# Software-pipelining the edge-message MLP of the last layer across PE, ACT, DVE and Pool

A Trainium2 kernel in raw Bass, reviewed for correctness before it was run.

## The reference

~~~python
import numpy as np
import jax
import jax.numpy as jnp
def _softmax(x, axis=-1):
    return jax.nn.softmax(x, axis=axis)
def _gelu(x):
    return jax.nn.gelu(x, approximate=True)
def _silu(x):
    return jax.nn.silu(x)
def _sigmoid(x):
    return jax.nn.sigmoid(x)
def _layernorm(x, axis=-1, eps=1e-05):
    m = jnp.mean(x, axis=axis, keepdims=True)
    v = jnp.var(x, axis=axis, keepdims=True)
    return (x - m) / jnp.sqrt(v + eps)
def _scatter_add(tgt, idx, src, axis=0):
    return tgt.at[idx].add(src)
def _segment_sum(src, seg, n):
    return jax.ops.segment_sum(src, seg, n)
kernel_name = 'mk_gnn_resnorm_d4_gnn_r32_e9d445'
def setup_inputs(seed: int=0):
    np.random.seed(seed)
    _w = jnp.asarray
    def _rec_inputs():
        import jax
        import jax.numpy as jnp
        _gk = jax.random.key(seed)
        x = -0.000202 + 1 * jax.random.normal(jax.random.fold_in(_gk, 1), (50000, 128), jnp.float32)
        src = jax.random.randint(jax.random.fold_in(_gk, 2), (25000,), 0, 50000, jnp.int32)
        dst = jnp.minimum((50000 * jax.random.uniform(jax.random.fold_in(_gk, 3), (25000,)) ** 2.0).astype(jnp.int32), 49999)
        _o = jnp.argsort(dst, stable=True)
        src = src[_o]
        dst = dst[_o]
        edge_attr_64 = 0.000167468 + 1.0002 * jax.random.normal(jax.random.fold_in(_gk, 12), (25000, 64), jnp.float32)
        edge_weight = jax.random.uniform(jax.random.fold_in(_gk, 14), (25000,), jnp.float32, 0.0, 1)
        return (x, src, dst, edge_attr_64, edge_weight)
    x, src, dst, edge_attr_64, edge_weight = _rec_inputs()
    def _L0_gnn_setup():
        import jax, jax.numpy as jnp
        import numpy as np
        N = 50000
        DEG = 16
        E = N * DEG
        IN_FEATS = 128
        HEADS = 8
        OUT_FEATS = 16
        key = jax.random.key(seed)
        k1, k2, k3, k4, k5, k6 = jax.random.split(key, 6)
        h = jax.random.normal(k1, (N, IN_FEATS), dtype=jnp.float32)
        edge_weight = jax.random.uniform(k2, (E,), dtype=jnp.float32)
        src = jax.random.randint(k3, (E,), 0, N, dtype=jnp.int32)
        dst = jnp.repeat(jnp.arange(N, dtype=jnp.int32), DEG)
        W_fc = jax.random.normal(k4, (HEADS * OUT_FEATS, IN_FEATS), dtype=jnp.float32) * (1.0 / np.sqrt(IN_FEATS))
        w_attn = jax.random.normal(k5, (OUT_FEATS,), dtype=jnp.float32) * (1.0 / np.sqrt(OUT_FEATS))
        bias = jax.random.normal(k6, (HEADS * OUT_FEATS,), dtype=jnp.float32) * 0.02
        return {'h': h, 'edge_weight': edge_weight, 'src': src, 'dst': dst, 'W_fc': W_fc, 'w_attn': w_attn, 'bias': bias}
    _L0_gnn_all = _L0_gnn_setup()
    _L0_gnn_in = {k: v for k, v in _L0_gnn_all.items() if k in ('W_fc', 'w_attn', 'bias')}
    del _L0_gnn_all
    def _L1_gnn_setup():
        import jax, jax.numpy as jnp
        import numpy as np
        N_NODES = 50000
        N_EDGES = 25000
        IN_DIM = 128
        OUT_DIM = 128
        NUM_HEADS = 8
        HEAD_DIM = OUT_DIM // NUM_HEADS
        LN_EPS = 1e-05
        key = jax.random.key(seed)
        ks = jax.random.split(key, 8)
        def xavier(k, shape, fan_in, fan_out):
            a = float(np.sqrt(6.0 / (fan_in + fan_out)))
            return jax.random.uniform(k, shape, jnp.float32, -a, a)
        x = jax.random.normal(ks[0], (N_NODES, IN_DIM), jnp.float32)
        edge_index = jax.random.randint(ks[1], (2, N_EDGES), 0, N_NODES, jnp.int32)
        W_src = xavier(ks[2], (IN_DIM, OUT_DIM), IN_DIM, OUT_DIM)
        W_dst = xavier(ks[3], (IN_DIM, OUT_DIM), IN_DIM, OUT_DIM)
        attn = xavier(ks[4], (NUM_HEADS, HEAD_DIM), HEAD_DIM, NUM_HEADS)
        W_out = xavier(ks[5], (OUT_DIM, OUT_DIM), OUT_DIM, OUT_DIM)
        b_out = jnp.zeros((OUT_DIM,), jnp.float32)
        gamma = jnp.ones((OUT_DIM,), jnp.float32)
        beta = jnp.zeros((OUT_DIM,), jnp.float32)
        return {'x': x, 'edge_index': edge_index, 'W_src': W_src, 'W_dst': W_dst, 'attn': attn, 'W_out': W_out, 'b_out': b_out, 'gamma': gamma, 'beta': beta}
    _L1_gnn_all = _L1_gnn_setup()
    _L1_gnn_in = {k: v for k, v in _L1_gnn_all.items() if k in ('W_src', 'W_dst', 'attn', 'W_out', 'b_out', 'gamma', 'beta')}
    del _L1_gnn_all
    def _L2_gnn_setup():
        import jax, jax.numpy as jnp
        import numpy as np
        NEG_SLOPE = 0.2
        EPS = 1e-16
        N_NODES = 3125
        N_EDGES = 50000
        CHANNELS = 128
        M_LAYERS = 3
        def _gat_conv(x, src, dst, W, a_src, a_dst, b, n_nodes):
            h = x @ W
            s = h @ a_src
            d = h @ a_dst
            e = s[src] + d[dst]
            e = jnp.where(e > 0, e, NEG_SLOPE * e)
            e_max = jax.ops.segment_max(e, dst, num_segments=n_nodes)
            e_max = jnp.where(jnp.isfinite(e_max), e_max, 0.0)
            w = jnp.exp(e - e_max[dst])
            denom = jax.ops.segment_sum(w, dst, num_segments=n_nodes)
            alpha = w / (denom[dst] + EPS)
            out = jax.ops.segment_sum(alpha[:, None] * h[src], dst, num_segments=n_nodes)
            return out + b
        key = jax.random.key(seed)
        k1, k2, k3, k4, k5 = jax.random.split(key, 5)
        x = jax.random.normal(k1, (N_NODES, CHANNELS), dtype=jnp.float32)
        edge_index = jax.random.randint(k2, (2, N_EDGES), 0, N_NODES, dtype=jnp.int64)
        Ws = jax.random.normal(k3, (M_LAYERS, CHANNELS, CHANNELS), dtype=jnp.float32) / np.sqrt(CHANNELS)
        att_src = jax.random.normal(k4, (M_LAYERS, CHANNELS), dtype=jnp.float32) / np.sqrt(CHANNELS)
        att_dst = jax.random.normal(k5, (M_LAYERS, CHANNELS), dtype=jnp.float32) / np.sqrt(CHANNELS)
        bias = jnp.zeros((M_LAYERS, CHANNELS), dtype=jnp.float32)
        return {'x': x, 'edge_index': edge_index, 'Ws': Ws, 'att_src': att_src, 'att_dst': att_dst, 'bias': bias}
    _L2_gnn_all = _L2_gnn_setup()
    _L2_gnn_in = {k: v for k, v in _L2_gnn_all.items() if k in ('Ws', 'att_src', 'att_dst', 'bias')}
    del _L2_gnn_all
    def _L3_gnn_setup():
        import jax, jax.numpy as jnp
        import numpy as np
        N_NODES = 3125
        NODE_DIM = 128
        EDGE_DIM = 64
        HIDDEN_DIM = 256
        N_EDGES = 20000
        key = jax.random.key(seed)
        k1, k2, k3, k4, k5, k6, k7 = jax.random.split(key, 7)
        x = jax.random.normal(k1, (N_NODES, NODE_DIM), dtype=jnp.float32)
        edge_index = jax.random.randint(k2, (2, N_EDGES), 0, N_NODES, dtype=jnp.int64)
        edge_attr = jax.random.normal(k3, (N_EDGES, EDGE_DIM), dtype=jnp.float32)
        in_dim = 2 * NODE_DIM + EDGE_DIM
        lim1 = 1.0 / np.sqrt(in_dim)
        lim2 = 1.0 / np.sqrt(HIDDEN_DIM)
        W1 = jax.random.uniform(k4, (in_dim, HIDDEN_DIM), minval=-lim1, maxval=lim1, dtype=jnp.float32)
        b1 = jax.random.uniform(k5, (HIDDEN_DIM,), minval=-lim1, maxval=lim1, dtype=jnp.float32)
        W2 = jax.random.uniform(k6, (HIDDEN_DIM, NODE_DIM), minval=-lim2, maxval=lim2, dtype=jnp.float32)
        b2 = jax.random.uniform(k7, (NODE_DIM,), minval=-lim2, maxval=lim2, dtype=jnp.float32)
        return {'x': x, 'edge_index': edge_index, 'edge_attr': edge_attr, 'W1': W1, 'b1': b1, 'W2': W2, 'b2': b2}
    _L3_gnn_all = _L3_gnn_setup()
    _L3_gnn_in = {k: v for k, v in _L3_gnn_all.items() if k in ('W1', 'b1', 'W2', 'b2')}
    del _L3_gnn_all
    return {'x': x, 'src': src, 'dst': dst, 'edge_attr_64': edge_attr_64, 'edge_weight': edge_weight, 'L0_gnn_W_fc': _L0_gnn_in['W_fc'], 'L0_gnn_w_attn': _L0_gnn_in['w_attn'], 'L0_gnn_bias': _L0_gnn_in['bias'], 'L1_gnn_W_src': _L1_gnn_in['W_src'], 'L1_gnn_W_dst': _L1_gnn_in['W_dst'], 'L1_gnn_attn': _L1_gnn_in['attn'], 'L1_gnn_W_out': _L1_gnn_in['W_out'], 'L1_gnn_b_out': _L1_gnn_in['b_out'], 'L1_gnn_gamma': _L1_gnn_in['gamma'], 'L1_gnn_beta': _L1_gnn_in['beta'], 'L2_gnn_Ws': _L2_gnn_in['Ws'], 'L2_gnn_att_src': _L2_gnn_in['att_src'], 'L2_gnn_att_dst': _L2_gnn_in['att_dst'], 'L2_gnn_bias': _L2_gnn_in['bias'], 'L3_gnn_W1': _L3_gnn_in['W1'], 'L3_gnn_b1': _L3_gnn_in['b1'], 'L3_gnn_W2': _L3_gnn_in['W2'], 'L3_gnn_b2': _L3_gnn_in['b2']}
def reference(x, src, dst, edge_attr_64, edge_weight, L0_gnn_W_fc, L0_gnn_w_attn, L0_gnn_bias, L1_gnn_W_src, L1_gnn_W_dst, L1_gnn_attn, L1_gnn_W_out, L1_gnn_b_out, L1_gnn_gamma, L1_gnn_beta, L2_gnn_Ws, L2_gnn_att_src, L2_gnn_att_dst, L2_gnn_bias, L3_gnn_W1, L3_gnn_b1, L3_gnn_W2, L3_gnn_b2):
    import jax
    import jax.numpy as jnp
    def _L0_gnn_ref(h, edge_weight, src, dst, W_fc, w_attn, bias):
        import jax, jax.numpy as jnp
        import numpy as np
        N = 50000
        DEG = 16
        E = N * DEG
        IN_FEATS = 128
        HEADS = 8
        OUT_FEATS = 16
        n = h.shape[0]
        hp = (h @ W_fc.T).reshape(n, HEADS, OUT_FEATS)
        score = jnp.einsum('ehf,f->eh', hp[src] + hp[dst], w_attn)
        e = jax.nn.leaky_relu(score + jnp.log1p(edge_weight)[:, None])
        m = jax.ops.segment_max(e, dst, num_segments=n)
        ex = jnp.exp(e - m[dst])
        denom = jax.ops.segment_sum(ex, dst, num_segments=n)
        alpha = ex / denom[dst]
        out = jax.ops.segment_sum(alpha[..., None] * hp[src], dst, num_segments=n)
        return out.reshape(n, HEADS * OUT_FEATS) + bias
    def _L1_gnn_ref(x, edge_index, W_src, W_dst, attn, W_out, b_out, gamma, beta):
        import jax, jax.numpy as jnp
        import numpy as np
        N_NODES = 50000
        N_EDGES = 25000
        IN_DIM = 128
        OUT_DIM = 128
        NUM_HEADS = 8
        HEAD_DIM = OUT_DIM // NUM_HEADS
        LN_EPS = 1e-05
        N = x.shape[0]
        H, D = attn.shape
        src, dst = (edge_index[0], edge_index[1])
        h_src = (x @ W_src).reshape(N, H, D)
        h_dst = (x @ W_dst).reshape(N, H, D)
        h_src_e = h_src[src]
        e = jax.nn.leaky_relu(h_src_e + h_dst[dst], 0.2)
        s = jnp.einsum('ehd,hd->eh', e, attn)
        m = jax.ops.segment_max(s, dst, num_segments=N)
        exp = jnp.exp(s - m[dst])
        denom = jax.ops.segment_sum(exp, dst, num_segments=N)
        alpha = exp / (denom[dst] + 1e-08)
        msg = (h_src_e * alpha[..., None]).reshape(-1, H * D)
        out = jax.ops.segment_sum(msg, dst, num_segments=N)
        out = out @ W_out + b_out
        out = out + x
        mu = jnp.mean(out, axis=-1, keepdims=True)
        var = jnp.var(out, axis=-1, keepdims=True)
        out = (out - mu) * jax.lax.rsqrt(var + LN_EPS) * gamma + beta
        return out
    def _L2_gnn_ref(x, edge_index, Ws, att_src, att_dst, bias):
        import jax, jax.numpy as jnp
        import numpy as np
        NEG_SLOPE = 0.2
        EPS = 1e-16
        N_NODES = 3125
        N_EDGES = 50000
        CHANNELS = 128
        M_LAYERS = 3
        def _gat_conv(x, src, dst, W, a_src, a_dst, b, n_nodes):
            h = x @ W
            s = h @ a_src
            d = h @ a_dst
            e = s[src] + d[dst]
            e = jnp.where(e > 0, e, NEG_SLOPE * e)
            e_max = jax.ops.segment_max(e, dst, num_segments=n_nodes)
            e_max = jnp.where(jnp.isfinite(e_max), e_max, 0.0)
            w = jnp.exp(e - e_max[dst])
            denom = jax.ops.segment_sum(w, dst, num_segments=n_nodes)
            alpha = w / (denom[dst] + EPS)
            out = jax.ops.segment_sum(alpha[:, None] * h[src], dst, num_segments=n_nodes)
            return out + b
        n = x.shape[0]
        loop = jnp.arange(n, dtype=edge_index.dtype)
        src = jnp.concatenate([edge_index[0], loop])
        dst = jnp.concatenate([edge_index[1], loop])
        for m in range(Ws.shape[0]):
            x = x + jax.nn.sigmoid(_gat_conv(x, src, dst, Ws[m], att_src[m], att_dst[m], bias[m], n))
        return x
    def _L3_gnn_ref(x, edge_index, edge_attr, W1, b1, W2, b2):
        import jax, jax.numpy as jnp
        import numpy as np
        N_NODES = 3125
        NODE_DIM = 128
        EDGE_DIM = 64
        HIDDEN_DIM = 256
        N_EDGES = 20000
        row = edge_index[0]
        col = edge_index[1]
        msg = jnp.concatenate([x[row], x[col], edge_attr], axis=-1)
        h = jax.nn.relu(msg @ W1 + b1)
        msg_out = h @ W2 + b2
        out = jax.ops.segment_sum(msg_out, row, num_segments=x.shape[0])
        return out
    edge_index = jnp.stack([src, dst])
    x = _layernorm(x + _L0_gnn_ref(x, edge_weight, src, dst, L0_gnn_W_fc, L0_gnn_w_attn, L0_gnn_bias), axis=-1)
    x = _layernorm(x + _L1_gnn_ref(x, edge_index, L1_gnn_W_src, L1_gnn_W_dst, L1_gnn_attn, L1_gnn_W_out, L1_gnn_b_out, L1_gnn_gamma, L1_gnn_beta), axis=-1)
    x = _layernorm(x + _L2_gnn_ref(x, edge_index, L2_gnn_Ws, L2_gnn_att_src, L2_gnn_att_dst, L2_gnn_bias), axis=-1)
    x = _layernorm(x + _L3_gnn_ref(x, edge_index, edge_attr_64, L3_gnn_W1, L3_gnn_b1, L3_gnn_W2, L3_gnn_b2), axis=-1)
    return x
_drawn_inputs = setup_inputs
def setup_inputs(seed=0):
    import zlib
    import numpy as np
    out = dict(_drawn_inputs(seed))
    spreads = {'L1_gnn_b_out': (0.0, 0.1),
     'L1_gnn_gamma': (1.0, 0.2),
     'L1_gnn_beta': (0.0, 0.1),
     'L2_gnn_bias': (0.0, 0.437)}
    factors = {'edge_weight': 3.761,
     'L1_gnn_W_dst': 3.457,
     'L2_gnn_att_dst': 23.356,
     'L3_gnn_b1': 5.477,
     'L0_gnn_bias': 2.67}
    for name, (base, spread) in spreads.items():
        noise = np.random.default_rng([zlib.crc32(name.encode()), seed]).standard_normal(out[name].shape)
        drawn = base * np.exp(spread * noise) if base else spread * noise
        out[name] = jnp.asarray(drawn.astype(out[name].dtype))
    for name, factor in factors.items():
        out[name] = (out[name] * factor).astype(out[name].dtype)
    return out
~~~

## The kernel before

This version passed the check below.

Parts that the change does not touch are left out, as marked.

~~~python
import concourse.bass as bass
from concourse import mybir
from contextlib import ExitStack
fp32 = mybir.dt.float32
i32 = mybir.dt.int32
bf16 = mybir.dt.bfloat16
ALU = mybir.AluOpType
ACT = mybir.ActivationFunctionType
AX = mybir.AxisListType
P = 128
N_NODES = 50000
N_EDGES = 25000
D = 128
HEADS = 8
HD = D // HEADS
J = -(-N_EDGES // P)
SLOTS = P * J
ET = 4
EG = J // ET
NT = 8
NGRP = -(-N_NODES // (P * NT))
NPAD = NGRP * P * NT
TAIL = (N_NODES - (NGRP - 1) * P * NT) // NT
EXT = D + 2
ROWS = SLOTS + N_NODES
SKIP = 60000
BIG = 1.0e38
LN_EPS = 1e-5
SCAN = HEADS + D
SPREAD = EG * (ET + 1) - 1
assert EG == NGRP and EG % 2 == 1
PAIRS = EG // 2
# ... lines 33 to 54 left out
def hold(eng, sem, value):
# ... lines 56 to 58 left out
    if not isinstance(value, int):
        eng.nop(nofuse=True)
def back(g):
    return g * -1 + (EG - 1)
def skewed(eng, parts, n=2):
    top = max(lag for _, lag in parts)
    start = -(-(top + n) // n) * n
# ... lines 66 to 78 left out
    for s in range(EG - 1, EG + top):
        one(s)
def groups(eng, body):
    body(0, 0, 0, True)
    body(1, 1, 0, True)
# ... lines 84 to 87 left out
def build(nc, x, src, dst, ew, ea, w0t, w_attn, bias0, w_src, w_dst, attn, w_out, b_out, gamma, beta,
          w2, a_src, a_dst, b2, w31, b31, w32, b32, out):
    ctx = ExitStack()
    with ctx:
        def sb(name, shape, dt=fp32):
            return ctx.enter_context(nc.sbuf_tensor(name, shape, dt))
        def sem(name):
            return ctx.enter_context(nc.semaphore(name))
        def two(name):
            return [sem(f"{name}{b}") for b in range(2)]
        def dram(name, shape, dt=fp32):
            return nc.dram_tensor(name, shape, dt, kind="Internal").ap()
# ... lines 100 to 157 left out
        H = sb("H", [P, J, EXT])
        S = sb("S", [P, HEADS, J])
        F = sb("F", [P, HEADS, J])
        B = sb("B", [P, HEADS, J])
# ... lines 162 to 171 left out
        bufb = sb("bufb", [P, 2, NT, D])
        bufc = sb("bufc", [P, NT, D])
        bufd = sb("bufd", [P, NT, D])
        bufT = sb("bufT", [P, 2, NT, D])
        trow = sb("trow", [P, 3, NT, EXT])
        gbuf = sb("gbuf", [P, 2, ET, EXT])
        av = bufb[:, 0, 0:6, :].rearrange("p (m t) f -> p m t f", m=3)
        w0a = bufd[:, 2, :]
        eab = trow[:, 0:2, :, :].rearrange("p b r e -> p b (r e)")[:, :, 0:ET * 64].rearrange(
            "p b (j f) -> p b j f", f=64)
        eaT = trow[0:64, 2, :, :].rearrange("p r e -> p (r e)")[:, 0:ET * P]
        srep = bufd[:, ET:2 * ET, :]
        cnt = sb("cnt", [P, ET])
        idf = sb("idf", [P, ET])
        idx_add = sb("idx_add", [P, 2, ET], i32)
        real = sb("real", [P, J])
        spare = sb("spare", [P, 1])
        spare_i = sb("spare_i", [P, 1], i32)
        st = sb("st", [P, 4, NT, 6])
        mvs = sb("mvs", [P, 4, 2, NT, 2])
        rs = sb("rs", [P, 4, 2, NT])
        nmr = sb("nmr", [P, 4, NT])
        half = sb("half", [P, NT])
        Hflat = H[:, :, :].rearrange("p j e -> p (j e)")
        n_dense = [0]
        def dense_buf(n):
            at = n_dense[0]
            n_dense[0] += n * NT * D
            return Hflat[:, at:at + n * NT * D].rearrange("p (b r f) -> p b r f", b=n, f=D)
        fx, fy = (Hflat[:, n * 4 * NT * D:(n + 1) * 4 * NT * D].rearrange("p (b r f) -> p b r f", b=4, f=D)
                  for n in range(2))
        dx, da, dx1, dy, dt_, dx2, dxm, dx3 = (dense_buf(n) for n in (2, 2, 2, 2, 2, 2, 2, 2))
        dsig, dT, du = dense_buf(3), dense_buf(3), dense_buf(2)
        PS = [ctx.enter_context(nc.psum_tensor(f"ps{i}", [P, 512], fp32)) for i in range(8)]
        def bc(ap, n):
            return ap.unsqueeze(1).broadcast_to([P, n, D])
        def rows4(ap, g):
            return ap[0:SLOTS, :].rearrange("(p j) w -> p j w", p=P)[:, bass.ds(g * ET, ET), :]
        def node_rows(ap, g, off=0, parts=P):
            return ap[bass.ds(off + g * (P * NT), parts * NT), :].rearrange("(p r) w -> p r w", r=NT)
        s_ld = sem("s_loads")
        s_pset = sem("s_pool_setup")
        s_vset = sem("s_dve_setup")
        s_eset = sem("s_pe_setup")
        s_aset = sem("s_act_setup")
        s_slots = sem("s_slot_table_set")
        s_scat = two("s_slots_scattered")
# ... lines 219 to 223 left out
        def idx(n):
            at[0] += n * EG
            return From(s_idx, at[0] - n * EG)
        gi0, s_scq, s_mapq, gi1, gi2, gi3, gi4, s_asq, gi5 = (idx(n) for n in (2, 2, 2, 1, 1, 1, 1, 1, 1))
        s_gi = [gi0, gi1, gi2, gi3, gi4, gi5]
        s_tr = [sem(f"s_transposed{k}") for k in (0, 1)]
        s_ev = [sem(f"s_evacuated{k}") for k in (0, 1)]
        s_mm = [sem(f"s_projected{k}") for k in (0, 1)]
# ... lines 232 to 235 left out
        s_moved, s_exp, s_scan = sem("s_softmax_moved"), sem("s_softmax_exp"), sem("s_scanned")
        s_smp = [From(s_moved, n) for n in (0, 5, 10, 16, 22)]
        s_sme = [From(s_exp, n) for n in (0, 1, 2, 4, 6)]
        s_b = [From(s_scan, k * SCAN + (SPREAD if k else 0)) for k in K5]
        s_sp = {1: From(s_scan, SCAN), 5: From(s_scan, 5 * SCAN + SPREAD)}
        CLD = [16, 16, 16, 16, 16]
        s_states_in = two("s_states_loaded")
        CSD = {2: 16, 3: 16, 4: 32}
# ... lines 244 to 251 left out
        s_sg = {k: sem(f"s_slot_sigmoid{k}") for k in (2, 3, 4)}
        s_ct = {k: sem(f"s_slot_turned{k}") for k in (1, 2, 3)}
        s_ce = {k: sem(f"s_slot_T_kept{k}") for k in (1, 2, 3)}
        s_cm = {k: sem(f"s_slot_rows{k}") for k in (1, 2, 3)}
        s_cr = {k: sem(f"s_slot_rows_kept{k}") for k in (1, 2, 3)}
# ... lines 257 to 261 left out
        s_slots_out, s_rows_out = two("s_slots_stored"), two("s_rows_stored")
        s_cs = [[From(s_slots_out[b], (PAIRS + 1 - b) * 16 * k) for b in range(2)] for k in K5]
        s_ts = {k: [From(s_rows_out[b], (PAIRS + 1 - b) * 16 * (k - 1)) for b in range(2)] for k in (1, 2, 3)}
        s_asc = two("s_acc_rows_scattered")
        s_accp = sem("s_acc_padding")
# ... lines 267 to 271 left out
        s_rd = [sem(f"s_dense_rstd{n}") for n in range(4)]
        s_dT = [sem(f"s_dense_turned{m}") for m in range(3)]
        s_dE = [sem(f"s_dense_T_kept{m}") for m in range(3)]
        s_dM = [sem(f"s_dense_product{m}") for m in range(3)]
        s_dS = [sem(f"s_dense_sigmoid{m}") for m in range(3)]
        s_dR = [sem(f"s_dense_rows_kept{m}") for m in range(3)]
        s_du = sem("s_dense_x2_added")
        s_dN = sem("s_dense_x3")
        s_dx1 = two("s_x1_stored")
        s_dx3 = two("s_x3_stored")
        s_dt2 = [sem(f"s_t2_stored{m}") for m in range(3)]
        s_el = two("s_edge_attr_loaded")
        s_ma = sem("s_message_act")
        s_mp = sem("s_message_pe")
        s_mv = sem("s_message_dve")
        s_add = sem("s_messages_added")
        s_fl = [sem(f"s_final_loaded{b}") for b in range(4)]
        s_fs = [sem(f"s_final_stored{b}") for b in range(4)]
        s_fv = sem("s_final_dve")
        s_fv2 = sem("s_final_out")
        s_fr = sem("s_final_rstd")
        MA, MP, MV = 7, 4, 1 + ET + 7
        AGG = [4 + 1 + 2 + 2 * ET, ET + 1, 2 * ET, 2 * ET, 2 * ET]
        XO = [ET, 1, 1, 1, ET]
        Z1 = 2 + 2 * ET
        DA1, DA2, DA3 = 2 * NT, 1 + NT + 2 * NT, NT + 2 + 2 * NT
        DB = [1, 1, 1 + 2 * NT]
        mark = {}
        block = ctx.enter_context(nc.Block())
        N_LOADS = 26
        heads = [HEADS, HEADS, 1, 1, 1]
        @block.vector
        def _(dve):
            v = nc.vector
            c = Chain(dve, s_vset)
            for t, val in ((half, -0.5), (zero, 0.0), (one, 1.0)):
                c.inc(v.memset(t[:], val))
            c.inc(v.memset(cont[:], 0.0))
            dve.wait_ge(s_ld, 16 * N_LOADS)
            c.inc(v.tensor_copy(key[:], dst_i[:]))
            c.inc(v.tensor_copy(src_f[:], src_i[:]))
            c.inc(v.tensor_copy(kx[:], kfn[:]))
            dve.wait_ge(s_pset, 5)
            c.inc(v.tensor_copy(slot_f[:], slot_i[:]))
            c.sync()
            kf, kl = key[:, 0:1], key[:, J - 1:J]
            c.inc(v.tensor_tensor(cont[:, 1:J], key[:, 1:J], key[:, 0:J - 1], ALU.is_equal))
            c.inc(v.tensor_scalar(firstm[:], key[:], kf, None, ALU.is_equal))
            c.inc(v.tensor_scalar(lastm[:], key[:], kl, None, ALU.is_equal))
            c.inc(v.tensor_scalar(dstc[:], key[:], float(N_NODES - 1), None, ALU.min))
            c.inc(v.tensor_tensor(cols[:, 0:1], kf, kx[:, 1:2], ALU.is_equal))
            c.inc(v.tensor_tensor(cols[:, 1:2], kf, kl, ALU.is_equal))
            c.inc(v.tensor_tensor(cols[:, 2:3], kl, kx[:, 0:1], ALU.is_equal))
            c.sync()
            c.inc(v.tensor_scalar(pen[:], cont[:], 1.0, BIG, ALU.subtract, ALU.mult))
# ... lines 327 to 637 left out
            def dense_b(m):
# ... lines 639 to 651 left out
                    if m == 2:
                        stats(c, lambda i: dxm[:, b, i, :], NT, 3, b)
                    c.finish()
                return body
            skewed(dve, [(dense_a1, 0), (dense_a3, 1), (dense_b(0), 2), (dense_a2, 0), (dense_b(2), 3),
                         (dense_b(1), 2)])
            def spread_rows(k):
                def body(g, b, r, first):
                    c = Chain(dve, s_sp[k])
                    start = isinstance(g, int) and g == 0
                    c.start(g, ET + 1, 0 if start else -1)
                    hold(dve, s_raw[k][b], r * 16 + 16)
                    if start:
                        hold(dve, s_ga[k][0], 80)
                    if not first:
                        hold(dve, s_tr[1] if k == 1 else s_mp, g - 1 if k == 1 else g * MP - 2 * MP + 1)
                    raw = gbuf[:, b, :, 0:D]
                    c.link(v.tensor_tensor(raw, raw, endm[:, bass.ds(back(g) * ET, ET)].unsqueeze(2).broadcast_to(
                        [P, ET, D]), ALU.mult))
                    for i in range(ET - 2 if start else ET - 1, -1, -1):
                        prev = bufa[:, b, ET + i + 1, :] if i < ET - 1 else bufa[:, 1 - b, ET, :]
                        c.link(v.scalar_tensor_tensor(bufa[:, b, ET + i, :], prev, cont[:, bass.ds(back(g) * ET + (i + 1), 1)],
                                                      gbuf[:, b, i, 0:D], ALU.mult, ALU.add))
                    if start:
                        c.n += 1
                    c.finish()
                return body
            def score1(g, b, r, first):
                c = Chain(dve, s_sv[1])
                c.start(g, 3)
                hold(dve, s_he[1], g * 2 + 2)
                c.link(v.tensor_tensor(bufb[:, b, 0:ET, :], bufb[:, b, 0:ET, :],
                                       PS[6 + b][:, :].rearrange("p (j f) -> p j f", f=D), ALU.max))
                c.link(v.tensor_tensor(bufb[:, b, 0:ET, :], bufb[:, b, 0:ET, :], bc(attn_bc[:], ET), ALU.mult))
                c.inc(v.tensor_reduce(S[:, :, bass.ds(back(g) * ET, ET)].rearrange("p h j -> p j h"),
                                      bufb[:, b, 0:ET, :].rearrange("p j (h f) -> p j h f", f=HD), AX.X, ALU.add))
                c.finish()
            skewed(dve, [(spread_rows(1), 0), (score1, 1)])
            scan_messages(1, softmax(1))
            slot_update(1)
            for k in (2, 3, 4):
                scan_messages(k, softmax(k))
                slot_update(k)
            def dedup(g, b, r, first):
                c = Chain(dve, s_mv)
                c.start(g, MV)
                sj = src_f[:, bass.ds(back(g) * ET, ET)]
                c.inc(v.tensor_copy(srep, sj.unsqueeze(2).broadcast_to([P, ET, P])))
                mark["srep"] = c.n
                hold(dve, s_mp, g * MP + 1)
                if not (isinstance(g, int) and g == 0):
                    hold(dve, s_mp, g * MP)
                for i in range(ET):
                    c.inc(v.tensor_scalar(bufc[:, i, :], PS[3][:, i * P:(i + 1) * P], src_f[:, bass.ds(back(g) * ET + i, 1)],
                                          None, ALU.is_equal))
                mark["same"] = c.n
                c.sync()
                c.link(v.tensor_tensor(bufc[:, ET:2 * ET, :], bufc[:, 0:ET, :], bc(tri[:], ET), ALU.mult))
                c.link(v.tensor_reduce(cnt[:], bufc[:, ET:2 * ET, :], AX.X, ALU.add))
                c.link(v.tensor_scalar(cnt[:], cnt[:], 0.0, None, ALU.is_equal))
                c.link(v.tensor_tensor(cnt[:], cnt[:], real[:, bass.ds(back(g) * ET, ET)], ALU.mult))
                c.link(v.tensor_scalar(idf[:], sj, spare[:, 0:1], None, ALU.subtract))
                c.link(v.tensor_tensor(idf[:], idf[:], cnt[:], ALU.mult))
                if not first:
                    hold(dve, s_add, g * 64 - 64)
                c.link(v.tensor_scalar(idx_add[:, b, :], idf[:], spare[:, 0:1], None, ALU.add))
                c.finish()
            skewed(dve, [(spread_rows(5), 0), (dedup, 1)])
            dve.wait_ge(s_mv, EG * MV)
            def final_stats(g, b, r, first):
                c = Chain(dve, s_fv)
                c.start(g, 2 * NT)
                hold(dve, s_fl[b], r * 16 + 16)
                stats(c, lambda i: fx[:, b, i, :], NT, b, 0)
                c.finish()
            skewed(dve, [(final_stats, 0)], 4)
        @block.scalar
        def _(act):
            a = nc.scalar
            def move(to, of, sem_):
                a.activation(to, of, ACT.Copy).then_inc(sem_, 1)
            act.wait_ge(s_ld, 16 * N_LOADS)
            act.wait_ge(s_vset, 4)
            a.activation(lew[:], lew[:], ACT.Ln, bias=one[:, 0:1]).then_inc(s_aset, 1)
            def project(k):
                def body(g, b, r, first):
                    hold(act, s_tr[k], g + 1)
                    if not first:
                        hold(act, s_mm[k], g - 1)
                    move(bufT[:, b, 0:ET, :], PS[b][:, :].rearrange("p (j f) -> p j f", f=P), s_ev[k])
                    move(bufT[:, b, ET:2 * ET, :], PS[2 + b][:, :].rearrange("p (j f) -> p j f", f=P), s_ev[k])
                    hold(act, s_mm[k], g + 1)
                    move(H[:, bass.ds((back(g) if k else g) * ET, ET), 0:D], PS[4 + b][:, :].rearrange("p (j f) -> p j f", f=D), s_he[k])
# ... lines 745 to 750 left out
            def exps(k):
                nh = heads[k]
                act.wait_ge(s_sm[k], mark[f"exp{k}"])
                a.activation(S[:, 0:nh, :], S[:, 0:nh, :], ACT.Exp).then_inc(s_exp, 1)
                if k >= 2:
# ... lines 756 to 837 left out
            def dense_scale(g, b, r, first):
# ... lines 839 to 841 left out
                for i in range(NT):
                    a.activation(dx3[:, b, i, :], dxm[:, b, i, :], ACT.Identity, scale=rs[:, 3, b, i:i + 1],
                                 bias=nmr[:, b, i:i + 1]).then_inc(s_dN, 1)
            project(0)
            exps(0)
            act.wait_ge(s_agg[0], EG * AGG[0])
            (turned0, rows0), (turned1, rows1), (turned2, rows2) = (dense_m(m) for m in range(3))
            skewed(act, [(turned0, 2), (turned2, 3), (rows0, 2), (rows2, 3), (turned1, 2), (dense_a4, 1), (rows1, 2),
                         (dense_scale, 3)])
            for q in range(2):
# ... lines 852 to 860 left out
            slot_update(1)
            for k in (2, 3, 4):
                act.wait_ge(s_agg[k - 1], EG * AGG[k - 1])
                act.wait_ge(s_xo[k - 1], EG * XO[k - 1])
                def keep(g, b, r, first, k=k):
                    hold(act, s_ga[k][b], r * 64 + 64)
                    move(H[:, bass.ds(g * ET, ET), :], gbuf[:, b, :, :], s_he[k])
                groups(act, keep)
                exps(k)
                for q in range(2):
                    hold(act, s_ts[k - 1][q], (PAIRS + 1 - q) * 16)
                slot_update(k)
            for q in range(2):
                hold(act, s_cs[4][q], (PAIRS + 1 - q) * 16)
                act.wait_ge(s_asc[q], (PAIRS + 1 - q) * 64)
            def message(g, b, r, first):
                hold(act, s_mp, g * MP + 1)
                for q in range(2):
                    move(bufT[:, 0, q * ET:(q + 1) * ET, :], PS[q][:, :].rearrange("p (j f) -> p j f", f=P), s_ma)
                move(eaT, PS[2][0:64, :], s_ma)
                hold(act, s_mp, g * MP + 2)
                for q in range(2):
                    a.activation(bufT[:, 1, q * ET:(q + 1) * ET, :], PS[4 + q][:, :].rearrange("p (j f) -> p j f", f=P),
                                 ACT.Relu, bias=b31c[:, q:q + 1]).then_inc(s_ma, 1)
                hold(act, s_mp, g * MP + 3)
                move(bufd[:, 0:ET, :], PS[6][:, :].rearrange("p (j f) -> p j f", f=D), s_ma)
                hold(act, s_mp, g * MP + 4)
                if not first:
                    hold(act, s_add, g * 64 - 64)
                move(bufb[:, b, 0:ET, :], PS[7][:, :].rearrange("p (j f) -> p j f", f=D), s_ma)
            groups(act, message)
            def final_scale(g, b, r, first):
                hold(act, s_fr, g * 4 + 4)
                if not first:
                    hold(act, s_fs[b], r * 16)
                for i in range(NT):
                    last = a.activation(fy[:, b, i, :], fx[:, b, i, :], ACT.Identity, scale=rs[:, b, 0, i:i + 1],
                                        bias=nmr[:, b, i:i + 1])
                last.then_inc(s_fv2, 1)
            skewed(act, [(final_scale, 0)], 4)
        @block.tensor
        def _(pe):
            t = nc.tensor
            def mm(to, w, m, start=True, stop=True):
                return t.matmul(to, w, m, start=start, stop=stop)
            pe.wait_ge(s_pset, 9)
            pe.wait_ge(s_vset, mark["rep"])
            t.transpose(PS[0][:, 0:P], bufc[:, 0, :], ident[:])
            t.transpose(PS[0][:, P:2 * P], bufc[:, 1, :], ident[:])
            for n in range(4):
                last = t.transpose(PS[1][0:8, n * P:(n + 1) * P], crep[:, n, :], ident[:])
            last.then_inc(s_eset, 1)
            pe.wait_ge(s_vset, mark["spread_slots"])
            pe.wait_ge(s_pset, 11)
            mm(PS[1][:, 0:1], right[:], dd[:, 0:1]).then_inc(s_eset, 1)
            pe.wait_ge(s_vset, mark["setup"])
            def project(k):
                def body(g, b, r, first):
# ... lines 919 to 925 left out
                    for i in range(ET):
                        last = t.transpose(PS[2 + b][:, i * P:(i + 1) * P], bufa[:, b, ET + i, :], ident[:])
                    last.then_inc(s_tr[k], 1)
                    hold(pe, s_ev[k], g * 2 + 2)
                    if not first:
# ... lines 931 to 947 left out
            def softmax(k):
                nh = heads[k]
                if k >= 2:
                    pe.wait_ge(s_sm[k], mark[f"spread{k}"])
                    mm(PS[1][:, 0:1], right[:], dd[:, 0:1]).then_inc(s_moved, 1)
                for d in "fb":
                    pe.wait_ge(s_sm[k], mark[f"col{d}{k}"])
                    t.transpose(PS[0][0:nh, 0:P], colv[:, 0:nh], ident[:]).then_inc(s_moved, 1)
                    pe.wait_ge(s_sm[k], mark[f"row{d}{k}"])
                    t.transpose(PS[1][:, 0:nh], rowc[0:nh, :], ident[0:nh, 0:nh]).then_inc(s_moved, 1)
                pe.wait_ge(s_sm[k], mark[f"sums{k}"])
                hold(pe, s_b[k], SCAN)
                mm(PS[0][:, 0:D], left[:], H[:, J - 1, 0:D])
                mm(PS[0][:, D:D + nh], left[:], F[:, 0:nh, J - 1]).then_inc(s_moved, 1)
            def ext(m, to, xT, n):
                for i in range(n):
# ... lines 964 to 967 left out
            def slot_update(k):
# ... lines 969 to 986 left out
                def turn_out(g, b, r, first):
# ... lines 988 to 990 left out
                    for i in range(ET):
                        last = t.transpose(PS[1][:, i * P:(i + 1) * P], bufb[:, b, i, :], ident[:])
                    last.then_inc(s_ct[k], 1)
                def to_rows(g, b, r, first):
                    hold(pe, s_ce[k], g + 1)
                    if not (isinstance(g, int) and g == 0):
                        hold(pe, s_cr[k], g * 4)
                    ext(k - 1, 3, lambda i: bufT[:, 1, i, :], ET).then_inc(s_cm[k], 1)
                if k == 1:
                    skewed(pe, [(turn_agg, 0), (turn_out, 4), (times_wout, 0), (to_rows, 5)])
                else:
                    skewed(pe, [(turn_out, 0), (to_rows, 0)])
            def dense_m(m):
# ... lines 1004 to 1020 left out
                def product(g, b, r, first):
                    if m == 0:
                        if not (isinstance(g, int) and g == 0):
                            hold(pe, s_dR[0], g * 3)
                    elif m == 1:
                        if not (isinstance(g, int) and g == 0):
                            hold(pe, s_dR[2], g * 3)
                    else:
                        hold(pe, s_dR[1], g * 3 + 3)
                    for i in range(NT):
                        if i % ET == 0:
                            hold(pe, s_dE[m], g * 2 + i // ET + 1)
                        o = PS[banks + i // 3][:, (i % 3) * EXT:(i % 3 + 1) * EXT]
                        mm(o, dT[:, m, i, :], wext[:, m, :], stop=False)
                        last = mm(o, ones3[:], b3[:, m, :], start=False)
                        if i in (2, 5, 7):
                            last.then_inc(s_dM[m], 1)
                return turn, product
            project(0)
            softmax(0)
            pe.wait_ge(s_sm[0], mark["cf0"])
            (turn0, product0), (turn1, product1), (turn2, product2) = (dense_m(m) for m in range(3))
            skewed(pe, [(turn0, 0), (turn2, 1), (product0, 0), (product2, 1), (turn1, 0), (product1, 0)])
            for m in range(3):
                pe.wait_ge(s_dR[m], EG * 3)
            project(1)
            softmax(1)
            pe.wait_ge(s_sm[1], mark["cf1"])
            slot_update(1)
            for k in (2, 3, 4):
                pe.wait_ge(s_cr[k - 1], EG * 4)
                softmax(k)
                pe.wait_ge(s_sm[k], mark[f"cf{k}"])
                slot_update(k)
            def message(g, b, r, first):
                hold(pe, s_ga[5][b], r * 64 + (80 - 16 * b))
                hold(pe, s_sp[5], g * (ET + 1) + ET)
                hold(pe, s_el[b], r * 16 + 16)
                hold(pe, s_mv, g * MV + mark["srep"])
                for i in range(ET):
                    at = slice(i * P, (i + 1) * P)
                    t.transpose(PS[0][:, at], bufa[:, b, i, :], ident[:])
                    t.transpose(PS[1][:, at], bufa[:, b, ET + i, :], ident[:])
                    t.transpose(PS[2][0:64, at], eab[:, b, i, :], ident[:])
                    last = t.transpose(PS[3][:, at], srep[:, i, :], ident[:])
                last.then_inc(s_mp, 1)
                hold(pe, s_ma, g * MA + 3)
                for q in range(2):
                    o = PS[4 + q][:, :]
                    at = slice(q * P, (q + 1) * P)
                    mm(o, w31a[:, at], bufT[:, 0, 0:ET, :].rearrange("p j f -> p (j f)"), stop=False)
                    mm(o, w31b[:, at], bufT[:, 0, ET:2 * ET, :].rearrange("p j f -> p (j f)"), start=False, stop=False)
                    last = mm(o, w31c[:, at], eaT, start=False)
                last.then_inc(s_mp, 1)
                hold(pe, s_ma, g * MA + 5)
                for i in range(ET):
                    o = PS[6][:, i * D:(i + 1) * D]
                    mm(o, bufT[:, 1, i, :], w32s[:, 0, :], stop=False)
                    mm(o, bufT[:, 1, ET + i, :], w32s[:, 1, :], start=False, stop=False)
                    last = mm(o, ones3[:], b3[:, 4, 0:D], start=False)
                last.then_inc(s_mp, 1)
                hold(pe, s_ma, g * MA + 6)
                hold(pe, s_mv, g * MV + mark["same"])
                for i in range(ET):
                    last = mm(PS[7][:, i * D:(i + 1) * D], bufc[:, i, :], bufd[:, i, :])
                last.then_inc(s_mp, 1)
            groups(pe, message)
        @block.gpsimd
        def _(pool):
            q = nc.gpsimd
            c = Chain(pool, s_pset)
            c.link(q.memset(ident[:], 0.0))
            c.inc(q.affine_select(out=ident[:], in_=ident[:], compare_op=ALU.not_equal, fill=1.0, base=0,
                                  pattern=[[-1, P]], channel_multiplier=1))
            c.link(q.memset(tri[:], 1.0))
            c.inc(q.affine_select(out=tri[:], in_=tri[:], compare_op=ALU.is_gt, fill=0.0, base=0,
                                  pattern=[[-1, P]], channel_multiplier=1))
            c.inc(q.iota(slot_i[:], pattern=[[1, J]], base=0, channel_multiplier=J))
            c.inc(q.iota(node_i[:], pattern=[[1, NPAD // P]], base=SLOTS, channel_multiplier=NPAD // P))
            c.inc(q.memset(kfn[:], -1))
            c.inc(q.memset(brow[:], 0.0))
            c.inc(q.memset(ones3[:], 1.0))
            c.sync()
            pool.wait_ge(s_vset, mark["lr"])
            c.inc(q.affine_select(out=left[:], in_=left[:], compare_op=ALU.is_gt, fill=0.0, base=0,
                                  pattern=[[1, P]], channel_multiplier=-1))
            c.inc(q.affine_select(out=right[:], in_=right[:], compare_op=ALU.is_gt, fill=0.0, base=0,
                                  pattern=[[-1, P]], channel_multiplier=1))
            c.link(q.iota(spare_i[:], pattern=[[0, 1]], base=N_NODES, channel_multiplier=1))
            pool.wait_ge(s_vset, mark["setup"])
            def fetch(table, idx, to, cur_, b, sem_):
                for i in range(ET):
# ... lines 1113 to 1175 left out
            def dense_a(g, b, r, first):
                hold(pool, s_dl[b], r * 16 + 16)
                if not first:
                    hold(pool, s_A[1], g * DA2 - DA2)
                q.tensor_tensor(da[:, b], dx[:, b], bc(bias_bc[:], NT), ALU.add).then_inc(s_da_, 1)
            def dense_t(g, b, r, first):
                hold(pool, s_A[1], g * DA2 + DA2)
                if not first:
                    hold(pool, s_A[2], g * DA3 - DA3)
                q.tensor_tensor(dt_[:, b], dx1[:, b], bc(bet_bc[:], NT), ALU.add).then_inc(s_dtt, 1)
            pool.wait_ge(s_agg[0], EG * AGG[0])
            def dense_u(g, b, r, first):
# ... lines 1188 to 1228 left out
            def x_beta(g, b, r, first):
                hold(pool, s_cl[1][b], r * CLD[1] + CLD[1])
                if not first:
                    hold(pool, s_z, g * Z1 - Z1)
                q.tensor_tensor(bufa[:, b, ET:2 * ET, :], bufa[:, b, 0:ET, :], bc(bet_bc[:], ET), ALU.add).then_inc(s_xb, 1)
            skewed(pool, [(root(s_y[1], 1 + 2 * ET, s_rc[1], 0, ET, True), 1),
                          (root(s_z, Z1, s_rc2, 1, ET, True, True), 2), (x_beta, 0)])
            for k in (2, 3, 4):
                stored(k - 1)
                def gather1(g, b, r, first, k=k):
# ... lines 1239 to 1244 left out
                    fetch(t2[k - 2][:, :], None, lambda i: gbuf[:, b, i, :], cur, b, s_ga[k][b])
                groups(pool, gather1)
                for b in range(2):
                    pool.wait_ge(s_ga[k][b], (PAIRS + 1 - b) * 64)
# ... lines 1249 to 1251 left out
            def scatter_acc(g, b, r, first):
# ... lines 1253 to 1257 left out
                hold(pool, s_xo[4], g * ET + ET)
                for i in range(ET):
                    q.indirect_dma_start(out=acc[:, :], out_offset=bass.IndirectOffsetOnAxis(ap=cur[:, b, i:i + 1], axis=0),
                                         in_=bufb[:, b, i, :], in_offset=None, bounds_check=N_NODES - 1,
                                         oob_is_err=False).then_inc(s_asc[b], 16)
            skewed(pool, [(root(s_y[4], 2 + 2 * ET, s_rc[4], 0, ET), 0), (scatter_acc, 1)])
            for b in range(2):
                pool.wait_ge(s_asc[b], (PAIRS + 1 - b) * 64)
            stored(4)
            def add(g, b, r, more=True):
                c = Chain(pool, s_gi[5])
                if more:
                    c.start(g, 1, 2)
                    hold(pool, s_ga[5][b], r * 64 + (80 - 16 * b))
                    c.link(q.tensor_copy(cur[:, b, :], gsrc[:, bass.ds(back(g) * ET - 2 * ET, ET)]))
                hold(pool, s_ma, g * MA + MA)
                hold(pool, s_mv, g * MV + MV)
                for i in range(ET):
                    if not (isinstance(g, int) and g == 0 and i == 0):
                        hold(pool, s_add, g * 64 + i * 16)
                    q.indirect_dma_start(out=acc[:, :], out_offset=bass.IndirectOffsetOnAxis(ap=idx_add[:, b, i:i + 1], axis=0),
                                         in_=bufb[:, b, i, :], in_offset=None, compute_op=ALU.add).then_inc(s_add, 16)
                    if more:
                        q.indirect_dma_start(out=bufa[:, b, i, :], out_offset=None, in_=t3[:, :],
                                             in_offset=bass.IndirectOffsetOnAxis(ap=cur[:, b, i:i + 1], axis=0)
                                             ).then_inc(s_ga[5][b], 16)
            first_gathers = gather_src(5, t3[:, :])
            for g in range(2):
                first_gathers(g, g, 0, True)
            add(0, 0, 0)
            add(1, 1, 0)
# ... lines 1289 to 1293 left out
            add(EG - 1, 0, PAIRS, False)
            skewed(pool, [(root(s_fv, 2 * NT, s_fr, None, NT, True), 0)], 4)
        @block.sync
        def _(sp):
# ... lines 1298 to 1338 left out
            def slots(k):
# ... lines 1340 to 1363 left out
                skewed(sp, {0: [(load_, 0), (store, 2)],
# ... lines 1365 to 1367 left out
                            4: [(load_, 0), (load_state, 0), (store, 3)]}[k])
            sp.wait_ge(s_tr[0], EG)
            all_of(s_xst, 16)
            slots(0)
# ... lines 1372 to 1390 left out
            def store_x3(g, b, r, first):
# ... lines 1392 to 1394 left out
                sp.dma_start(node_rows(acc, g, 0, n), dx3[0:n, b, :, :]).then_inc(s_dx3[b], 16)
            skewed(sp, [(dense_load, 0), (store_rows(2), 4), (store_rows(0), 3), (store_x1, 1), (store_rows(1), 3),
                        (store_x3, 4)])
            def load_raw(k, table):
                def body(g, b, r, first):
                    if not first:
                        hold(sp, s_sp[k], g * (ET + 1) - (ET + 2))
                    sp.dma_start(gbuf[:, b, :, 0:D], rows4(table, back(g))).then_inc(s_slots_in[b], 16)
                return body
            groups(sp, load_raw(1, t1))
            sp.wait_ge(s_tr[1], EG)
            slots(1)
            for k in (2, 3, 4):
                all_of(s_cs[k - 1], 16)
                all_of(s_ts[k - 1], 16)
                sp.wait_ge(s_xo[k - 1], EG * XO[k - 1])
                sp.wait_ge(s_he[k], EG)
                slots(k)
            def edge_attr(g, b, r, first):
                if not first:
                    hold(sp, s_mp, g * MP - 2 * MP + 1)
                sp.dma_start(eab[:, b, :, :], rows4(ea, back(g))).then_inc(s_el[b], 16)
            all_of(s_cs[4], 16)
            skewed(sp, [(load_raw(5, t3), 0), (edge_attr, 0)])
            sp.wait_ge(s_add, EG * 64)
            sp.wait_ge(s_mp, EG * MP)
            def final_load(g, b, r, first):
                n = parts_of(g)
                if not first:
                    hold(sp, s_fv2, g - 3)
                sp.dma_start(fx[0:n, b, :, :], node_rows(acc, g, 0, n)).then_inc(s_fl[b], 16)
            def final_store(g, b, r, first):
                n = parts_of(g)
                hold(sp, s_fv2, g + 1)
                sp.dma_start(node_rows(out, g, 0, n), fy[0:n, b, :, :]).then_inc(s_fs[b], 16)
            skewed(sp, [(final_load, 0), (final_store, 2)], 4)
            for b in range(4):
                sp.wait_ge(s_fs[b], (EG // 4 + (b == 0)) * 16)
            all_of(s_el, 16)
def kernel(**inputs):
    import numpy as np
# ... lines 1436 to 1468 left out
    for name, a in arrays.items():
        a = np.ascontiguousarray(a)
        fed[f"in_{name}"] = a
        aps[name] = nc.dram_tensor(f"in_{name}", a.shape, mybir.dt.from_np(a.dtype), kind="ExternalInput").ap()
    aps["out"] = nc.dram_tensor("out_0", (N_NODES, D), fp32, kind="ExternalOutput").ap()
# ... lines 1474 to 1477 left out
~~~

## The change

The last layer's message stage ran each group of 512 edges as one serial chain between PE and ACT. This version splits that chain into transpose, hidden, message and duplicate-sum stages. It interleaves two consecutive groups with `skewed`, so that PE works on one group while ACT evacuates the other. The transpose, hidden and message stages each get their own counters, made by continuing the slot-transpose semaphores `s_ct` and `s_ce` from their final value `EG`; the duplicate-sum stage keeps `s_mp` and `s_ma`. The duplicate-source matrix moves into two buffers carved from the idle `H` area.

~~~diff
--- before.py
+++ after.py
@@ -199,8 +199,10 @@
             n_dense[0] += n * NT * D
             return Hflat[:, at:at + n * NT * D].rearrange("p (b r f) -> p b r f", b=n, f=D)
         fx, fy = (Hflat[:, n * 4 * NT * D:(n + 1) * 4 * NT * D].rearrange("p (b r f) -> p b r f", b=4, f=D)
                   for n in range(2))
+        at3 = 2 * 4 * NT * D
+        same = Hflat[:, at3:at3 + 2 * ET * P].rearrange("p (b i q) -> p b i q", b=2, i=ET)
         dx, da, dx1, dy, dt_, dx2, dxm, dx3 = (dense_buf(n) for n in (2, 2, 2, 2, 2, 2, 2, 2))
         dsig, dT, du = dense_buf(3), dense_buf(3), dense_buf(2)
         PS = [ctx.enter_context(nc.psum_tensor(f"ps{i}", [P, 512], fp32)) for i in range(8)]
         def bc(ap, n):
@@ -283,15 +285,17 @@
         s_el = two("s_edge_attr_loaded")
         s_ma = sem("s_message_act")
         s_mp = sem("s_message_pe")
         s_mv = sem("s_message_dve")
+        s_m1, s_m2, s_m3 = (From(s_ct[k], EG) for k in (1, 2, 3))
+        s_a1, s_a2, s_a3 = (From(s_ce[k], EG) for k in (1, 2, 3))
         s_add = sem("s_messages_added")
         s_fl = [sem(f"s_final_loaded{b}") for b in range(4)]
         s_fs = [sem(f"s_final_stored{b}") for b in range(4)]
         s_fv = sem("s_final_dve")
         s_fv2 = sem("s_final_out")
         s_fr = sem("s_final_rstd")
-        MA, MP, MV = 7, 4, 1 + ET + 7
+        MV = 1 + ET + 7
         AGG = [4 + 1 + 2 + 2 * ET, ET + 1, 2 * ET, 2 * ET, 2 * ET]
         XO = [ET, 1, 1, 1, ET]
         Z1 = 2 + 2 * ET
         DA1, DA2, DA3 = 2 * NT, 1 + NT + 2 * NT, NT + 2 + 2 * NT
@@ -663,9 +667,9 @@
                     hold(dve, s_raw[k][b], r * 16 + 16)
                     if start:
                         hold(dve, s_ga[k][0], 80)
                     if not first:
-                        hold(dve, s_tr[1] if k == 1 else s_mp, g - 1 if k == 1 else g * MP - 2 * MP + 1)
+                        hold(dve, s_tr[1] if k == 1 else s_m1, g - 1)
                     raw = gbuf[:, b, :, 0:D]
                     c.link(v.tensor_tensor(raw, raw, endm[:, bass.ds(back(g) * ET, ET)].unsqueeze(2).broadcast_to(
                         [P, ET, D]), ALU.mult))
                     for i in range(ET - 2 if start else ET - 1, -1, -1):
@@ -697,17 +701,17 @@
                 c.start(g, MV)
                 sj = src_f[:, bass.ds(back(g) * ET, ET)]
                 c.inc(v.tensor_copy(srep, sj.unsqueeze(2).broadcast_to([P, ET, P])))
                 mark["srep"] = c.n
-                hold(dve, s_mp, g * MP + 1)
-                if not (isinstance(g, int) and g == 0):
-                    hold(dve, s_mp, g * MP)
+                hold(dve, s_m1, g + 1)
+                if not first:
+                    hold(dve, s_mp, g - 1)
                 for i in range(ET):
-                    c.inc(v.tensor_scalar(bufc[:, i, :], PS[3][:, i * P:(i + 1) * P], src_f[:, bass.ds(back(g) * ET + i, 1)],
-                                          None, ALU.is_equal))
+                    c.inc(v.tensor_scalar(same[:, b, i, :], PS[3][:, i * P:(i + 1) * P],
+                                          src_f[:, bass.ds(back(g) * ET + i, 1)], None, ALU.is_equal))
                 mark["same"] = c.n
                 c.sync()
-                c.link(v.tensor_tensor(bufc[:, ET:2 * ET, :], bufc[:, 0:ET, :], bc(tri[:], ET), ALU.mult))
+                c.link(v.tensor_tensor(bufc[:, ET:2 * ET, :], same[:, b, :, :], bc(tri[:], ET), ALU.mult))
                 c.link(v.tensor_reduce(cnt[:], bufc[:, ET:2 * ET, :], AX.X, ALU.add))
                 c.link(v.tensor_scalar(cnt[:], cnt[:], 0.0, None, ALU.is_equal))
                 c.link(v.tensor_tensor(cnt[:], cnt[:], real[:, bass.ds(back(g) * ET, ET)], ALU.mult))
                 c.link(v.tensor_scalar(idf[:], sj, spare[:, 0:1], None, ALU.subtract))
@@ -872,24 +876,29 @@
                 slot_update(k)
             for q in range(2):
                 hold(act, s_cs[4][q], (PAIRS + 1 - q) * 16)
                 act.wait_ge(s_asc[q], (PAIRS + 1 - q) * 64)
-            def message(g, b, r, first):
-                hold(act, s_mp, g * MP + 1)
+            def keep_inputs(g, b, r, first):
+                hold(act, s_m1, g + 1)
+                if not (isinstance(g, int) and g == 0):
+                    hold(act, s_m2, g)
                 for q in range(2):
-                    move(bufT[:, 0, q * ET:(q + 1) * ET, :], PS[q][:, :].rearrange("p (j f) -> p j f", f=P), s_ma)
-                move(eaT, PS[2][0:64, :], s_ma)
-                hold(act, s_mp, g * MP + 2)
+                    move(bufT[:, 0, q * ET:(q + 1) * ET, :], PS[q][:, :].rearrange("p (j f) -> p j f", f=P), s_a1.sem)
+                move(eaT, PS[2][0:64, :], s_a1.sem)
+            def keep_hidden(g, b, r, first):
+                hold(act, s_m2, g + 1)
                 for q in range(2):
                     a.activation(bufT[:, 1, q * ET:(q + 1) * ET, :], PS[4 + q][:, :].rearrange("p (j f) -> p j f", f=P),
-                                 ACT.Relu, bias=b31c[:, q:q + 1]).then_inc(s_ma, 1)
-                hold(act, s_mp, g * MP + 3)
-                move(bufd[:, 0:ET, :], PS[6][:, :].rearrange("p (j f) -> p j f", f=D), s_ma)
-                hold(act, s_mp, g * MP + 4)
+                                 ACT.Relu, bias=b31c[:, q:q + 1]).then_inc(s_a2.sem, 1)
+            def keep_messages(g, b, r, first):
+                hold(act, s_m3, g + 1)
+                move(bufd[:, 0:ET, :], PS[6][:, :].rearrange("p (j f) -> p j f", f=D), s_a3.sem)
+            def keep_sums(g, b, r, first):
+                hold(act, s_mp, g + 1)
                 if not first:
                     hold(act, s_add, g * 64 - 64)
                 move(bufb[:, b, 0:ET, :], PS[7][:, :].rearrange("p (j f) -> p j f", f=D), s_ma)
-            groups(act, message)
+            skewed(act, [(keep_inputs, 0), (keep_messages, 1), (keep_hidden, 0), (keep_sums, 1)])
             def final_scale(g, b, r, first):
                 hold(act, s_fr, g * 4 + 4)
                 if not first:
                     hold(act, s_fs[b], r * 16)
@@ -1051,41 +1060,52 @@
                 pe.wait_ge(s_cr[k - 1], EG * 4)
                 softmax(k)
                 pe.wait_ge(s_sm[k], mark[f"cf{k}"])
                 slot_update(k)
-            def message(g, b, r, first):
+            def turn_inputs(g, b, r, first):
                 hold(pe, s_ga[5][b], r * 64 + (80 - 16 * b))
                 hold(pe, s_sp[5], g * (ET + 1) + ET)
                 hold(pe, s_el[b], r * 16 + 16)
                 hold(pe, s_mv, g * MV + mark["srep"])
+                if not (isinstance(g, int) and g == 0):
+                    hold(pe, s_a1, g * 3)
                 for i in range(ET):
                     at = slice(i * P, (i + 1) * P)
                     t.transpose(PS[0][:, at], bufa[:, b, i, :], ident[:])
                     t.transpose(PS[1][:, at], bufa[:, b, ET + i, :], ident[:])
                     t.transpose(PS[2][0:64, at], eab[:, b, i, :], ident[:])
                     last = t.transpose(PS[3][:, at], srep[:, i, :], ident[:])
-                last.then_inc(s_mp, 1)
-                hold(pe, s_ma, g * MA + 3)
+                last.then_inc(s_m1.sem, 1)
+            def hidden(g, b, r, first):
+                hold(pe, s_a1, g * 3 + 3)
+                if not (isinstance(g, int) and g == 0):
+                    hold(pe, s_a2, g * 2)
                 for q in range(2):
                     o = PS[4 + q][:, :]
                     at = slice(q * P, (q + 1) * P)
                     mm(o, w31a[:, at], bufT[:, 0, 0:ET, :].rearrange("p j f -> p (j f)"), stop=False)
                     mm(o, w31b[:, at], bufT[:, 0, ET:2 * ET, :].rearrange("p j f -> p (j f)"), start=False, stop=False)
                     last = mm(o, w31c[:, at], eaT, start=False)
-                last.then_inc(s_mp, 1)
-                hold(pe, s_ma, g * MA + 5)
+                last.then_inc(s_m2.sem, 1)
+            def messages(g, b, r, first):
+                hold(pe, s_a2, g * 2 + 2)
+                if not (isinstance(g, int) and g == 0):
+                    hold(pe, s_a3, g)
                 for i in range(ET):
                     o = PS[6][:, i * D:(i + 1) * D]
                     mm(o, bufT[:, 1, i, :], w32s[:, 0, :], stop=False)
                     mm(o, bufT[:, 1, ET + i, :], w32s[:, 1, :], start=False, stop=False)
                     last = mm(o, ones3[:], b3[:, 4, 0:D], start=False)
+                last.then_inc(s_m3.sem, 1)
+            def sums(g, b, r, first):
+                hold(pe, s_a3, g + 1)
+                hold(pe, s_mv, g * MV + mark["same"])
+                if not (isinstance(g, int) and g == 0):
+                    hold(pe, s_ma, g)
+                for i in range(ET):
+                    last = mm(PS[7][:, i * D:(i + 1) * D], same[:, b, i, :], bufd[:, i, :])
                 last.then_inc(s_mp, 1)
-                hold(pe, s_ma, g * MA + 6)
-                hold(pe, s_mv, g * MV + mark["same"])
-                for i in range(ET):
-                    last = mm(PS[7][:, i * D:(i + 1) * D], bufc[:, i, :], bufd[:, i, :])
-                last.then_inc(s_mp, 1)
-            groups(pe, message)
+            skewed(pe, [(turn_inputs, 0), (messages, 1), (hidden, 0), (sums, 1)])
         @block.gpsimd
         def _(pool):
             q = nc.gpsimd
             c = Chain(pool, s_pset)
@@ -1269,9 +1289,9 @@
                 if more:
                     c.start(g, 1, 2)
                     hold(pool, s_ga[5][b], r * 64 + (80 - 16 * b))
                     c.link(q.tensor_copy(cur[:, b, :], gsrc[:, bass.ds(back(g) * ET - 2 * ET, ET)]))
-                hold(pool, s_ma, g * MA + MA)
+                hold(pool, s_ma, g + 1)
                 hold(pool, s_mv, g * MV + MV)
                 for i in range(ET):
                     if not (isinstance(g, int) and g == 0 and i == 0):
                         hold(pool, s_add, g * 64 + i * 16)
@@ -1411,14 +1431,14 @@
                 sp.wait_ge(s_he[k], EG)
                 slots(k)
             def edge_attr(g, b, r, first):
                 if not first:
-                    hold(sp, s_mp, g * MP - 2 * MP + 1)
+                    hold(sp, s_m1, g - 1)
                 sp.dma_start(eab[:, b, :, :], rows4(ea, back(g))).then_inc(s_el[b], 16)
             all_of(s_cs[4], 16)
             skewed(sp, [(load_raw(5, t3), 0), (edge_attr, 0)])
             sp.wait_ge(s_add, EG * 64)
-            sp.wait_ge(s_mp, EG * MP)
+            sp.wait_ge(s_mp, EG)
             def final_load(g, b, r, first):
                 n = parts_of(g)
                 if not first:
                     hold(sp, s_fv2, g - 3)
~~~

## The check

The check is the build for the chip, then a run in the instruction-level simulator with its race detector on. The run must end, and the outputs must be finite and agree with the reference within bounds. The ways it can end:

A. it passes
B. a data race: two accesses to the same memory (SBUF, PSUM or DRAM) that nothing orders, a PSUM bank conflict among them
C. a semaphore race: a wait that different increments can meet, or an increment or clear that is not ordered with a wait and can change what the wait sees
D. deadlock or hang: instructions wait on each other for ever, whether the build finds the cycle, the simulator stops, or the run times out
E. NaN or inf turns up in an output or on the way
F. wrong values: finite, but they differ from the reference by more than the check allows
G. a read of memory that was never written or still holds another tile's data, or an access out of bounds
H. the build refuses the kernel: no space, an operand or instruction that the hardware rules do not allow, or a check of the builder such as low-precision accumulation
I. the chip stops the program with an error

## The review, before the run

Step s on PE is turn_inputs(s), messages(s-1), hidden(s), sums(s-1). ACT mirrors it with keep_inputs(s), keep_messages(s-1), keep_hidden(s), keep_sums(s-1). DVE runs spread_rows(s), dedup(s-1).

**Recycled semaphores (least trusted place).** `s_m1..3` start at `EG` on `s_ct[1..3]`. `turn_out` increments each once per group, so the base is exactly 49. `s_a1..3` start at `EG` on `s_ce[1..3]`. `to_rows` waits for `g + 1` there, so one increment per group is implied, but the ACT lines are not shown. No other visible user remains after the slot phases. Message-stage increments come from one engine each.

**Increments against waits.**
- `s_a1`: two moves plus `eaT` make 3; waits are `g * 3` and `g * 3 + 3`.
- `s_a2`: 2 per group; waits are `g * 2` and `g * 2 + 2`.
- `s_a3`, `s_ma`, `s_mp`, `s_m1..3`: 1 per group; waits are `g`, `g + 1` or `g - 1`.
- Pool's `hold(pool, s_ma, g + 1)` and SP's `sp.wait_ge(s_mp, EG)` were rescaled to match.
- `MV` is still 1+4+7 = 12.

**PSUM.**
- PS[0..2]: turn_inputs(g) waits `s_a1 >= 3g`, so keep_inputs(g-1) has finished reading.
- PS[3]: turn_inputs(g) waits `g * MV + mark["srep"]`, which lies after all of dedup(g-1).
- PS[4..5], PS[6], PS[7]: PE waits `s_a2 >= 2g`, `s_a3 >= g` and `s_ma >= g` before rewriting each.
- Accumulation groups are closed before the next opens in the same bank.

**SBUF reuse.**
- `bufT[:, 0]` and `eaT`: keep_inputs(g) holds `s_m2 >= g`, so hidden(g-1) is done.
- `bufT[:, 1]` has no explicit hold. keep_hidden(g) follows keep_messages(g-1) on ACT, which waited `s_m3 >= g`, so messages(g-1) has read it.
- `bufd[:, 0:ET]` has no explicit hold either. keep_messages(g) follows keep_sums(g-1) in the previous step, which waited `s_mp >= g`, so sums(g-1) is done.
- `same[b]`: dedup(g) holds `s_mp >= g - 1`, so sums(g-2) is done. For g=2 that is 1. PE waits for `mark["same"]` before reading.
- `srep` stays single: dedup(g-1) waited `s_m1 >= g` before the copy of group g.
- `bufa` upper half and `eab`: both wait `s_m1 >= g - 1`, meaning turn_inputs(g-2) is done, as before.
- `bufb[b]` and `idx_add[b]` keep `s_add >= 64g - 64`. Gathers into `bufa` still follow `s_ma`.

**Placement of `same`.** It covers words 8192 to 9216 of `Hflat`, whose row is 196*130 = 25480 words. `fx` and `fy` end at 8192, so the final phase does not touch it. The dense buffers there belong to an earlier phase. Slot phase 4 used `H`; SP waits `all_of(s_cs[4], 16)` before `load_raw(5)`, and DVE waits for that load, so phase-4 results derived from `H` are stored first.

**Deadlock.** turn_inputs(s) needs `srep` of dedup(s), hence all of dedup(s-1). That needs turn_inputs(s-1), sums(s-3) and add(s-3), all from earlier steps. Its gather needs add(s-2), hence keep_sums(s-2) and sums(s-2), which PE issues in step s-1. Within a step, messages(s-1) uses keep_hidden(s-1) from ACT step s-1, hidden(s) uses keep_inputs(s), and sums(s-1) uses keep_messages(s-1) and dedup(s-1). No edge points forward. On PE and ACT the trailing step 49 runs only messages(48), sums(48) and their ACT partners.

**Numerics and build.** The arithmetic, operand shapes and dtypes are unchanged, `same[b]` is fully written before each use, and no SBUF or semaphore is added. The `.sem` attribute of `From` is out of sight, a small build risk.

Chances: A 87%, B 4%, C 3%, D 2%, E 0.5%, F 1%, G 0.5%, H 1.5%, I 0.5%.

Forecast: A

## The result

The version passed the check.

## Why

The run passed with the race detector on. The printed code shows why at most of the risky places. No run with a part left out is shown, so every slip named below is not run.

**Continued counters.** `From(s_ct[k], EG)` assumes that `s_ct[k]` ends at 49. `turn_out` increments it once per group, which gives 49. `s_ce` gets the same base; its increments are in left-out lines, though `hold(pe, s_ce[k], g + 1)` implies one per group. A base that is too low would let a wait pass on old increments. One that is too high would hang.

**Split counts.** `s_a1` rises by 3 per group (two moves and `eaT`), and its waits are `g * 3` and `g * 3 + 3`. `s_a2` rises by 2, and its waits are `g * 2` and `g * 2 + 2`. `s_mp` now ends at 49, and SP waits with `sp.wait_ge(s_mp, EG)`. A wait left there for the old total of 196 (`EG * MP` with `MP` at 4) would never return.

**Buffers with no hold of their own.** Two single buffers rest on the order of stages on a queue; ACT's list is `(keep_inputs, 0), (keep_messages, 1), (keep_hidden, 0), (keep_sums, 1)`.
- `bufT[:, 1]` is written by `keep_hidden(g)` and was read by `messages(g-1)`. In the same step `keep_messages(g-1)` has already held `s_m3` at `g`. PE's list gives the order a second time: `messages(g-1)` stands before `hidden(g)`, whose increment `keep_hidden(g)` waits for, and the Trainium skill's page "TensorE: Matmul & The Clock Gate" says that matmuls complete in program order. Swapping the two stages in ACT's list alone would therefore not overwrite the buffer too early; swapping them in PE's list as well would leave a race.
- `bufd[:, 0:ET]` is written by `keep_messages(g)` and was read by `sums(g-1)`. `keep_sums(g-1)`, one step earlier on ACT, held `s_mp` at `g`. On PE `sums(g-1)` also stands before `messages(g)`, whose increment `keep_messages(g)` waits for.

**PSUM.** The pipelining has PE work on group g while ACT or DVE may still work on group g-1, so each bank's rewrite must follow their reads of it. The new holds state this order for each bank, though the order of stages on PE and ACT together with the other waits already gives it:
- `s_a1` at `g * 3` for PS[0..2];
- `s_a2` at `g * 2` for PS[4..5];
- `s_a3` at `g` for PS[6];
- `s_ma` at `g` for PS[7].

PS[3] needs no new line. `g * MV + mark["srep"]` is reached only after all 12 increments of `dedup(g-1)`, its PS[3] reads included.

**`same`.** `dedup(g)` holds `s_mp` only at `g - 1`, that is, for `sums(g-2)`, and its hold on `s_m1` asks only for `turn_inputs(g)`, which PE issues before `sums(g-1)`. The two buffers make this enough. With the old single `bufc[:, 0:ET]` the same wait would let DVE overwrite the matrix that `sums(g-1)` reads. Its place, words 8192 to 9216 of a 25480-word row, begins where `fy` ends. Before phase 5, SP's `all_of(s_cs[4], 16)` precedes the raw loads that DVE waits for.

**Pool.** `add(g)` gathers into `bufa[:, b]` for group g+2 after `s_ma >= g + 1`. `keep_sums(g)` gives that increment after `keep_inputs(g)` saw `turn_inputs(g)` finished, so the transposes have read the buffer.

**No cycle.** On DVE, `spread_rows(s+1)` stands before `dedup(s)`, and PE's `turn_inputs(s)` waits for the latter's `srep`. `spread_rows(s+1)` itself holds `s_m1` only at `s`, which `turn_inputs(s-1)` gives.

**Not settled.** Most of the body of `skewed`, the class `From` and the increments of `s_ce` in the slot phases are left out. That they fit is inferred from the pass. Whether the pipelining is faster is not shown.

## On a chip

PE, ACT and DVE now overlap across groups in PS[0..7]. The Trainium skill's page "PSUM — Partial Sum Buffer" says a collision on one bank and quadrant raises an error and can return wrong data, so PE's waits before it rewrites a bank must hold under real timing; the code orders them, and no chip run is shown. The gain in time is also open, for nothing shown measures it.

## The review in hindsight

The forecast of A was right. A useful step was to look for what orders the two buffers that ACT writes with no hold of their own. The review found that `bufT[:, 1]` is covered by "keep_hidden(g) follows keep_messages(g-1) on ACT", and `bufd` by `keep_sums(g-1)` one step earlier. Both hold; it did not note that PE's own order covers the two buffers as well. It also worked out the `same` wait at g=2 with numbers.

The deadlock paragraph has a gap. It says turn_inputs(s) needs "`srep` of dedup(s), hence all of dedup(s-1)", but on the DVE queue `spread_rows(s+1)` also stands before `dedup(s)`. That edge was not closed there. `hold(dve, s_tr[1] if k == 1 else s_m1, g - 1)` closes it, because at g = s+1 it asks only for `turn_inputs(s-1)`. The raw load it waits for is held by `g * (ET + 1) - (ET + 2)`, which at that group is 5s - 1 and is met by `spread_rows` up to group s-1.

The placement argument for `same` rests on phase-4 results being stored. It does not list each reader of `H`, some of which may stand in left-out lines.

## What to carry to other kernels

When a serial chain between engines is split into lagged stages, list every single buffer and ask which wait earlier on the writer's own queue covers its last reader; the order of stages on the writer's or the reader's queue may be the only protection, so check both lists before reordering either. Recount every wait whose semaphore changed its increments per trip, those on other engines and after the loop included. If a finished semaphore is carried on from a base, check that its earlier phase ends at exactly that value. In a deadlock check, count each engine's lag separately, since the same group can sit in different steps on different queues.
